# A change to a kernel

A Trainium2 kernel in raw Bass. Each change is traced through the code before it is run; then its result is given, and at the end why.

## The inputs

From the reference program:

~~~python
kernel_name = 'mk_gnn_resnorm_d4_gnn_r8_f4ad85'
~~~

The reference program's inputs, by name, type and shape:

~~~text
x: float32 [1250, 512]
src: int32 [40000]
dst: int32 [40000]
edge_attr_32: float32 [40000, 32]
edge_attr_4: float32 [40000, 4]
edge_attr_96: float32 [40000, 96]
L0_gnn_W1: float32 [608, 1024]
L0_gnn_b1: float32 [1024]
L0_gnn_W2: float32 [1024, 1024]
L0_gnn_b2: float32 [1024]
L0_gnn_W3: float32 [1024, 512]
L0_gnn_b3: float32 [512]
L0_gnn_gamma: float32 [512]
L0_gnn_beta: float32 [512]
L1_gnn_W_pre0: float32 [128, 128]
L1_gnn_b_pre0: float32 [128]
L1_gnn_W_pre1: float32 [128, 128]
L1_gnn_W_nd0: float32 [128, 128]
L1_gnn_b_nd0: float32 [128]
L1_gnn_W_nd1: float32 [128, 128]
L1_gnn_W_g1: float32 [256, 256]
L1_gnn_b_g1: float32 [256]
L1_gnn_W_g2: float32 [256, 256]
L1_gnn_b_g2: float32 [256]
L1_gnn_W_f1: float32 [32, 32]
L1_gnn_W_f2: float32 [32, 512]
L1_gnn_W_s1: float32 [384, 32]
L1_gnn_W_s2: float32 [32, 512]
L1_gnn_W_o0: float32 [128, 128]
L1_gnn_b_o0: float32 [128]
L1_gnn_W_o1: float32 [128, 128]
L2_gnn_W_l: float32 [512, 512]
L2_gnn_b_l: float32 [512]
L2_gnn_W_r: float32 [512, 512]
L2_gnn_gamma: float32 [512]
L2_gnn_beta: float32 [512]
L3_gnn_Wq: float32 [2, 512, 512]
L3_gnn_bq: float32 [2, 512]
L3_gnn_Wk: float32 [2, 512, 512]
L3_gnn_Wv: float32 [2, 512, 512]
L3_gnn_Wo: float32 [2, 512, 512]
L3_gnn_bo: float32 [2, 512]
L3_gnn_W1: float32 [2, 256, 512]
L3_gnn_b1: float32 [2, 256]
L3_gnn_W2: float32 [2, 512, 256]
L3_gnn_b2: float32 [2, 512]
L3_gnn_g1: float32 [2, 512]
L3_gnn_beta1: float32 [2, 512]
L3_gnn_g2: float32 [2, 512]
L3_gnn_beta2: float32 [2, 512]
L3_gnn_ln_g: float32 [512]
L3_gnn_ln_b: float32 [512]
~~~

## The kernel

This version passes the check below. Parts that the changes do not touch are left out, as marked.

~~~python
from contextlib import ExitStack
import concourse.bass as bass
from concourse import mybir
P = 128
NODES, EDGES, D = 1250, 40000, 512
TILES = -(-NODES // P)
COLS = TILES * P
LAST = NODES - (TILES - 1) * P
SUB = 4
GROUP = SUB * P
GROUPS = (EDGES + TILES * (GROUP - 1)) // GROUP
GROUPS += -GROUPS % 4
EP = 125
EF = EDGES // EP
SLOTS = 4
CHUNK = 16
EA96, EA32, EA4 = 96, 32, 4
C_OTHER, C_KEY, REC = 132, 133, 136
CHUNKS = ((0, 512), (512, 512), (1024, 256))
BANK = 512
EPS = 1e-5
# ... lines 22 to 27 stand in the diff
I32 = mybir.dt.int32
ALU = mybir.AluOpType
ACT = mybir.ActivationFunctionType
AX = mybir.AxisListType
class Steps:
    def __init__(self, engine, sem, base=0):
        self.engine, self.sem, self.base, self.n = engine, sem, base, 0
    def done(self, ins):
        ins.then_inc(self.sem, 1)
        self.n += 1
    def settle(self):
        self.engine.wait_ge(self.sem, self.base + self.n)
class Core:
    def __init__(self, nc, ctx, a):
        self.nc, self.ctx, self.a = nc, ctx, a
        self.psum = ctx.enter_context(nc.psum_tensor("psum", [P, 8, BANK], F32))
        self.names = 0
    def sem(self, name):
        return self.ctx.enter_context(self.nc.semaphore(name))
    def keep(self, name, shape, dt=F32):
        return self.ctx.enter_context(self.nc.sbuf_tensor(name, shape, dt))
class Turn:
    def __init__(self, rnd, slot, slots, count):
        self.round, self.slot = rnd + slot // slots, slot % slots
# ... lines 52 to 54 left out
        self.two = self.slot % 2
# ... lines 56 to 59 left out
def in_turn(engine, step, ahead, behind, slots, count, peeled):
    def at(rnd, slot):
# ... lines 62 to 65 left out
        for slot in range(slots):
# ... lines 67 to 73 left out
def sort_edges(k):
    nc, a = k.nc, k.a
    with ExitStack() as ctx:
        def sb(name, shape, dt=F32):
            return ctx.enter_context(nc.sbuf_tensor(name, shape, dt))
        key_i = sb("key_i", [EP, EF], I32)
        other_i = sb("other_i", [EP, EF], I32)
        other_f = sb("other_f", [EP, EF])
        tile_i = sb("tile_i", [EP, EF], I32)
        tile_f = sb("tile_f", [EP, EF])
        key_f = sb("key_f", [EP, EF])
        local = sb("local", [EP, EF])
        ones = sb("ones", [EP, EF])
        member = sb("member", [EP, TILES, EF])
        rank = sb("rank", [EP, TILES, EF])
        total = sb("total", [EP, TILES])
        before = sb("before", [EP, EP])
        every = sb("every", [EP, EP])
        cnt_i = sb("cnt_i", [EP, TILES], I32)
        grp_i = sb("grp_i", [EP, TILES], I32)
        grp = sb("grp", [EP, TILES])
        grp_end = sb("grp_end", [EP, TILES])
        grp_start = sb("grp_start", [EP, TILES])
        offset = sb("offset", [EP, TILES])
        group_no = sb("group_no", [EP, GROUPS])
        group_tile = sb("group_tile", [EP, GROUPS])
        slot_f = sb("slot_f", [EP, EF])
        slot_i = sb("slot_i", [EP, EF], I32)
        blank = sb("blank", [P, SUB, REC])
        stage = [sb(f"stage{b}", [EP, CHUNK, REC]) for b in range(2)]
        index = [sb(f"index{b}", [EP, CHUNK], I32) for b in range(2)]
# ... lines 105 to 111 stand in the diff
        totals_ready = k.sem("totals_ready")
        offsets_summed = k.sem("offsets_summed")
        blank_ready = k.sem("blank_ready")
        blanked = k.sem("blanked")
        features_in = [k.sem(f"features_in{b}") for b in range(2)]
        staged = [k.sem(f"staged{b}") for b in range(2)]
        k.scattered = [k.sem(f"scattered{b}") for b in range(2)]
        picked = k.sem("picked")
        split_act, split_dve = k.sem("split_act"), k.sem("split_dve")
        hot_ready, hot_used, sums_out = k.sem("hot_ready"), k.sem("hot_used"), k.sem("sums_out")
# ... lines 122 to 129 stand in the diff
                chunk(1, i, False, False)
            chunk(0, rounds - 1, False, False)
            chunk(1, rounds - 1, False, True)
        with nc.Block() as block:
            @block.sync
            def _(sp):
                sp.dma_start(key_i[:], a["src"].rearrange("(p f) -> p f", p=EP)).then_inc(ends_loaded, 16)
                sp.dma_start(other_i[:], a["dst"].rearrange("(p f) -> p f", p=EP)).then_inc(ends_loaded, 16)
                sp.wait_ge(blank_ready, 1)
                sp.dma_start(k.records.rearrange("(g p t) c -> p g (t c)", p=P, t=SUB),
                             blank[:].rearrange("p t c -> p (t c)")[:, None, :]
                             .broadcast_to([P, GROUPS, SUB * REC])).then_inc(blanked, 16)
# ... lines 142 to 144 left out
                def fetch(b, i, first, last):
                    at = bass.ds((2 * i + b) * CHUNK, CHUNK)
                    if not first:
                        sp.wait_ge(split_dve, 2 * (2 * i + b) - 2)
                        sp.wait_ge(k.scattered[b], i * 16 * CHUNK)
                    sp.dma_start(stage[b][:, :, 0:EA96], ea96[:, at]).then_inc(features_in[b], 16)
                    sp.dma_start(stage[b][:, :, EA96:EA96 + EA32], ea32[:, at]).then_inc(features_in[b], 16)
                    sp.dma_start(stage[b][:, :, EA96 + EA32:C_OTHER], ea4[:, at]).then_inc(features_in[b], 16)
                chunks(sp, fetch)
            @block.gpsimd
            def _(pool):
# ... lines 156 to 168 left out
                st.done(nc.gpsimd.affine_select(out=k.ident[:], in_=k.ident[:], compare_op=ALU.not_equal, fill=1.0,
                                                base=0, pattern=[[-1, P]], channel_multiplier=1))
                st.settle()
                def scatter(b, i, first, last):
# ... lines 173 to 175 left out
                    for f in range(CHUNK):
                        nc.gpsimd.indirect_dma_start(
                            k.records[:, :], bass.IndirectOffsetOnAxis(ap=index[b][:, f:f + 1], axis=0),
                            stage[b][:, f, :], None).then_inc(k.scattered[b], 16)
# ... lines 180 to 200 stand in the diff
                    n = 2 * i + b
                    act.wait_ge(features_in[b], 48 * i + 48)
                    if not first:
                        act.wait_ge(hot_used, (n - 1) * CHUNK)
                    nc.scalar.activation(parts[b][:, 0], stage[b][:, :, 0:EA96], ACT.Copy).then_inc(split_act, 1)
                    act.wait_ge(split_dve, 2 * n + 1)
                    nc.scalar.activation(parts[b][:, 1], rest[:], ACT.Copy).then_inc(split_act, 1)
                chunks(act, split)
                act.wait_ge(hot_used, EF)
                nc.scalar.activation(k.sums_t[:], ps_sums[:, 0:COLS], ACT.Copy).then_inc(sums_out, 1)
            @block.vector
            def _(dve):
# ... lines 213 to 215 left out
                st.done(v.memset(ones[:], 1.0))
                st.settle()
                v.memset(blank[:, :, C_KEY:C_KEY + 1], -1.0).then_inc(blank_ready, 1)
# ... lines 219 to 269 stand in the diff
                    v.tensor_copy(index[b][:], slot_i[:, at])
# ... lines 271 to 288 stand in the diff
        def sb(name, shape, dt=F32):
            return ctx.enter_context(nc.sbuf_tensor(name, shape, dt))
        counts = sb("counts", [P, TILES * COLS])
        record = [sb(f"record{b}", [P, SUB, REC]) for b in range(SLOTS)]
        other_f = [sb(f"other_col{b}", [P, SUB]) for b in range(2)]
        key_hot = [sb(f"key_hot{b}", [P, SUB, P], BF16) for b in range(2)]
        other_hot = [sb(f"other_wide{t}", [P, COLS], BF16) for t in range(SUB)]
        cleared = k.sem("cleared")
        rec_in = [k.sem(f"rec_in{b}") for b in range(SLOTS)]
        key_ready, other_float, other_ready = k.sem("key_ready"), k.sem("other_float"), k.sem("other_ready")
        tile_counted, group_added, counts_out = k.sem("tile_counted"), k.sem("group_added"), k.sem("counts_out")
        ps = [k.psum[:, 4 * b:4 * b + 4, :] for b in range(2)]
        with nc.Block() as block:
            @block.sync
            def _(sp):
                for b in range(2):
                    sp.wait_ge(k.scattered[b], EF // CHUNK // 2 * 16 * CHUNK)
                def fetch(near):
# ... lines 307 to 309 left out
                    if n.reaches(SLOTS):
                        sp.wait_ge(key_ready, n.g - SLOTS + 1)
# ... lines 312 to 315 left out
                sp.wait_ge(group_added, GROUPS)
# ... lines 317 to 357 left out
            def _(dve):
                v = nc.vector
                dve.wait_ge(cleared, 1)
                def other(n, t):
# ... lines 362 to 365 left out
                    v.tensor_scalar(other_hot[t][:], k.node[:], other_f[n.two][:, t:t + 1], None,
                                    ALU.is_equal).then_inc(other_ready, 1)
                def add(n):
# ... lines 369 to 371 left out
                    row_tile = dve.value_load(k.group_tile[0:1, bass.ds(n.g, 1)], min_val=0, max_val=TILES - 1)
# ... lines 373 to 382 left out
def copy_to(k, act, out, in_):
    if act:
        return k.nc.scalar.activation(out, in_, ACT.Copy)
    return k.nc.vector.tensor_copy(out, in_)
# ... lines 387 to 399 left out
def through_banks(k, count, fill, drain, needs=()):
# ... lines 401 to 427 left out
def flip(k, tiles, pieces, out, needs=()):
    piece, wide = pieces
    batches = [(t, j, min(4, wide - j)) for t in range(tiles) for j in range(0, wide, 4)]
    def fill(n, bank):
        t, j, w = batches[n]
        for i in range(w):
            x = piece(t, j + i)
            last = k.nc.tensor.transpose(bank[0:x.shape[1], i * P:(i + 1) * P], x, k.ident[:])
        return last
# ... lines 437 to 441 left out
def features_out(k, outs, terms, finish, needs=()):
    def fill(n, bank):
        j, (c0, cw) = n // len(CHUNKS), CHUNKS[n % len(CHUNKS)]
        ts = terms(j)
        for i, (w, x) in enumerate(ts):
            last = k.nc.tensor.matmul(bank[:, 0:cw], w, x[:, c0:c0 + cw], start=i == 0, stop=i == len(ts) - 1)
        return last
    def drain(act, n, bank):
        j, (c0, cw) = n // len(CHUNKS), CHUNKS[n % len(CHUNKS)]
# ... lines 451 to 454 left out
def measured(k, count, fill, drain, piece, stats, needs=(), meanwhile=None):
# ... lines 456 to 527 left out
def batch_normed(k, outs, terms, combine, x, scale, shift, needs=()):
    k.names += 1
    with k.nc.sbuf_tensor(f"stats{k.names}", [P, outs, len(CHUNKS), 6], F32) as stats:
        def where(n):
            return n // len(CHUNKS), CHUNKS[n % len(CHUNKS)]
        def fill(n, bank):
            j, (c0, cw) = where(n)
            ts = terms(j)
            for i, (w, act) in enumerate(ts):
                last = k.nc.tensor.matmul(bank[:, 0:cw], w, act[:, c0:c0 + cw], start=i == 0, stop=i == len(ts) - 1)
            return last
# ... lines 539 to 544 left out
        measured(k, outs * len(CHUNKS), fill, drain, piece, lambda n: stats[:, n // len(CHUNKS), n % len(CHUNKS)], needs)
        apply_norm(k, x, stats, NODES, scale, shift)
def rows_normed(k, fill, drain, x, needs=(), meanwhile=None):
    k.names += 1
    with k.nc.sbuf_tensor(f"stats{k.names}", [P, TILES, 1, 6], F32) as stats:
        measured(k, TILES, fill, drain, lambda t: x[:, t], lambda t: stats[:, t, 0], needs, meanwhile)
        apply_norm(k, x, stats, D)
def row_products(k, terms):
    def fill(n, bank):
        ts = terms(n)
        for i, (x, w, at) in enumerate(ts):
            last = k.nc.tensor.matmul(bank[:, at], x, w, start=i == 0 or ts[i - 1][2] != at,
                                      stop=i == len(ts) - 1 or ts[i + 1][2] != at)
        return last
# ... lines 559 to 587 left out
def mlp_weights(k, scope):
    a = k.a
    def sb(name, shape):
        return scope.enter_context(k.nc.sbuf_tensor(name, shape, F32))
# ... lines 592 to 600 left out
def mlp_layer(k, weights):
    nc, a = k.nc, k.a
    with ExitStack() as ctx:
        def sb(name, shape, dt=F32):
            return ctx.enter_context(nc.sbuf_tensor(name, shape, dt))
# ... lines 606 to 627 left out
def split3(k, v, st, src, parts, rest):
    st.done(v.tensor_copy(parts[0], src))
    st.settle()
    st.done(v.tensor_tensor(rest, src, parts[0], ALU.subtract))
    st.settle()
    st.done(v.tensor_copy(parts[1], rest))
    st.settle()
    st.done(v.tensor_tensor(parts[2], rest, parts[1], ALU.subtract))
    st.settle()
def tensor_nodes(k, ctx):
    nc, a = k.nc, k.a
    outer = ctx
# ... lines 640 to 648 stand in the diff
            return ctx.enter_context(nc.sbuf_tensor(name, shape, dt))
        wp0, wp1, wn0, wn1 = (sb(n, [P, P]) for n in ("wp0", "wp1", "wn0", "wn1"))
# ... lines 651 to 663 stand in the diff
                 (wg1[:], weight(a["L1_gnn_W_g1"])), (wg2[:], weight(a["L1_gnn_W_g2"])),
                 (bg1[:], columns(a["L1_gnn_b_g1"])), (bg2[:], columns(a["L1_gnn_b_g2"])),
                 (ws1[:], weight(a["L1_gnn_W_s1"]))]
# ... lines 667 to 682 stand in the diff
            @block.vector
# ... lines 684 to 694 stand in the diff
                for r, first, second in ((0, 0, None), (1, 0, 1), (2, 0, 1), (3, 2, None)):
                    rows = slice(32 * r, 32 * r + 32)
                    st.done(v.tensor_copy(k.mix[rows, :, 0], part[rows, first]))
                    if second:
                        st.done(v.tensor_copy(k.mix[rows, :, 1], part[rows, second]))
                st.settle()
        def planar(t, j):
            return k.x[:, t, 0:P] if j == 0 else k.x[:, t, P + j - 1:D:3]
        flip(k, TILES, (planar, 4), lambda j, w, t: xp[:, j:j + w, t * P:(t + 1) * P])
# ... lines 704 to 711 stand in the diff
        with nc.Block() as block:
            @block.sync
            def _(sp):
                sp.dma_start(k.p1_d.rearrange("(t p) c -> p t c", p=P), p1[:, :, 0:384]).then_inc(k.tables, 16)
                sp.wait_ge(k.tables, 16)
            @block.vector
            def _(dve):
                st = Steps(dve, s2)
# ... lines 720 to 726 stand in the diff
        s3, s4 = k.sem("norms_summed"), k.sem("norms_rooted")
        with nc.Block() as block:
# ... lines 729 to 733 left out
            def _(dve):
                v = nc.vector
                st = Steps(dve, s3)
                st.done(v.tensor_tensor(hid[:, 0], xp[:, 1], xp[:, 1], ALU.mult))
# ... lines 738 to 747 left out
        with nc.Block() as block:
# ... lines 749 to 752 left out
            def _(dve):
                dve.wait_ge(s5, 1)
                nc.vector.tensor_tensor(hid[:], hid[:], sig[:], ALU.mult).then_inc(s6, 1)
# ... lines 756 to 759 left out
        with nc.Block() as block:
            @block.vector
            def _(dve):
                nc.vector.tensor_tensor(xp[:, 1:4], xp[:, 1:4], gate[:][:, None, :].broadcast_to([P, 3, COLS]),
                                        ALU.mult).then_inc(s7, 1)
# ... lines 765 to 773 left out
def paired(engine, front, back):
    rounds = GROUPS // 2
# ... lines 776 to 788 left out
def edge_hidden(k):
    nc = k.nc
    with ExitStack() as ctx:
        def sb(name, shape, dt=F32):
            return ctx.enter_context(nc.sbuf_tensor(name, shape, dt))
        record = [sb(f"rec_h{b}", [P, SUB, REC]) for b in range(SLOTS)]
        source = [sb(f"source{b}", [P, SUB, 384]) for b in range(SLOTS)]
        hot = [sb(f"hot{b}", [P, SUB, P], BF16) for b in range(2)]
        hot_t = [sb(f"hot_t{b}", [P, GROUP], BF16) for b in range(2)]
        attr_t = [sb(f"attr_t{b}", [EA32, GROUP]) for b in range(2)]
# ... lines 799 to 808 stand in the diff
        hot_ready, flipped, hot_copied = k.sem("h_hot"), k.sem("h_flipped"), k.sem("h_hot_copied")
        attr_copied = k.sem("h_attr_copied")
        target_out, multiplied, summed = k.sem("h_target"), k.sem("h_multiplied"), k.sem("h_summed")
        ip_flipped, ip_copied = k.sem("h_ip_flipped"), k.sem("h_ip_copied")
        begun, hidden_in, soft, hidden_out = k.sem("h_begun"), k.sem("h_in"), k.sem("h_soft"), k.sem("h_out")
        cast, rest_out = k.sem("h_cast"), k.sem("h_rest")
        halved = k.sem("h_halved")
        k.stored = stored
        ps_hot = k.psum[:, 0].bitcast(BF16)[:, 0:GROUP]
# ... lines 818 to 824 stand in the diff
                def fetch(n):
                    if n.reaches(SLOTS):
                        sp.wait_ge(flipped, n.g - SLOTS + 1)
                        sp.sem_inc(k.sp_ready, 1)
                        sp.wait_ge(source_in[n.slot], 64 * n.round)
                    sp.dma_start(record[n.slot][:], k.records[bass.ds(n.g * GROUP, GROUP), :]
                                 .rearrange("(p t) c -> p t c", p=P)).then_inc(rec_in[n.slot], 16)
                def store(n):
                    sp.wait_ge(cast, 2 * n.g + 2)
# ... lines 834 to 840 stand in the diff
                        fetch(near(3))
                    if near(-3).exists():
# ... lines 843 to 845 left out
            def _(pool):
                nc.gpsimd.memset(half[:], 0.5).then_inc(halved, 1)
                def gather(near):
                    n = near(0)
                    pool.wait_ge(rec_in[n.slot], 16 * n.round + 16)
                    if n.reaches(SLOTS):
                        pool.wait_ge(multiplied, (n.g - SLOTS + 1) * SUB)
# ... lines 853 to 861 left out
            def _(pe):
# ... lines 863 to 881 left out
                def ip_flips(n):
# ... lines 883 to 885 left out
                    for t in range(SUB):
                        last = nc.tensor.transpose(ps_ip[:, t * P:(t + 1) * P], ip[n.two][:, t], k.ident[:])
                    last.then_inc(ip_flipped, 1)
                def begin_hidden(n, row_tile):
# ... lines 890 to 903 stand in the diff
                        pe.wait_ge(hot_copied, here.g + 1)
                        row_tile = pe.value_load(k.group_tile[0:1, bass.ds(here.g, 1)], min_val=0, max_val=TILES - 1)
                        target(here, row_tile, 0)
                        target(here, row_tile, 1)
# ... lines 908 to 911 left out
                    if here.exists():
                        target(here, row_tile, 2)
                    if behind.exists():
                        end_hidden(behind)
                    if here.exists():
                        target(here, row_tile, 3)
                        begin_hidden(here, row_tile)
                over_groups(pe, step, 1, 1)
            @block.scalar
            def _(act):
                s = nc.scalar
                s.preload_act_table_set("natural_log_exp_and_others")
                act.wait_ge(halved, 1)
                def soften(n):
# ... lines 926 to 932 stand in the diff
                    s.activation(size[:], size[:], ACT.Ln, scale=0.5, bias=half[:, 0:1]).then_inc(soft, 1)
                def copy_ip(n):
                    act.wait_ge(ip_flipped, n.g + 1)
                    if n.reaches(1):
                        act.wait_ge(hidden_in, n.g)
                    s.activation(ip_t[:], ps_ip, ACT.Copy).then_inc(ip_copied, 1)
                def cast_part(n, j):
                    if j == 0:
                        act.wait_ge(hidden_out, n.g + 1)
                        if n.reaches(SLOTS):
# ... lines 943 to 945 left out
                    s.activation(parts[n.slot][:, j], hidden[:], ACT.Copy).then_inc(cast, 1)
                def copy_hot(n):
# ... lines 948 to 950 left out
                    s.activation(hot_t[n.two][:], ps_hot, ACT.Copy).then_inc(hot_copied, 1)
                def copy_attr(n):
                    s.activation(attr_t[n.two][:], ps_attr, ACT.Copy).then_inc(attr_copied, 1)
# ... lines 954 to 969 left out
            def _(dve):
# ... lines 971 to 979 left out
                def multiply(n, t):
# ... lines 981 to 986 left out
                    v.tensor_tensor(prod[t % 2][:], ps_target[t % 2].rearrange("p (m u) -> p m u", m=3),
                                    source[n.slot][:, t].rearrange("p (m u) -> p m u", m=3),
                                    ALU.mult).then_inc(multiplied, 1)
                def sum_up(n, t):
# ... lines 991 to 994 left out
                    v.tensor_reduce(ip[n.two][:, t], prod[t % 2][:].rearrange("p m u -> p u m"), AX.X,
                                    ALU.add).then_inc(summed, 1)
                def join(n):
# ... lines 998 to 1004 stand in the diff
                    if j:
                        dve.wait_ge(rest_out, 2 * n.g + 1)
                    v.tensor_tensor(hidden[:] if j == 0 else parts[n.slot][:, 2], hidden[:], parts[n.slot][:, j],
                                    ALU.subtract).then_inc(rest_out, 1)
# ... lines 1009 to 1030 left out
def edge_messages(k, summed_x):
    nc = k.nc
    with ExitStack() as ctx:
        def sb(name, shape, dt=F32):
# ... lines 1035 to 1041 stand in the diff
        z = [sb(f"z{b}", [P, P]) for b in range(2)]
        vz = [sb(f"vz{b}", [P, P]) for b in range(2)]
        message = [sb(f"message{t}", [P, 4, P]) for t in range(SUB)]
        second = [sb(f"second{t}", [P, 3, P]) for t in range(SUB)]
        rec_in = [k.sem(f"m_rec_in{b}") for b in range(SLOTS)]
        stack_in = [k.sem(f"m_stack_in{b}") for b in range(SLOTS)]
        source_in = [k.sem(f"m_source_in{b}") for b in range(SLOTS)]
# ... lines 1049 to 1057 left out
        def at(near, t):
            return near(t // SUB), t % SUB
        with nc.Block() as block:
            @block.sync
            def _(sp):
                for b in range(SLOTS):
                    sp.wait_ge(k.stored[b], GROUPS // SLOTS * 64)
                def fetch(near):
# ... lines 1066 to 1068 left out
                    if n.reaches(SLOTS):
                        sp.wait_ge(sent, (n.g - SLOTS + 1) * SUB)
                        sp.sem_inc(k.sp_ready, 1)
                        sp.wait_ge(source_in[n.slot], 64 * n.round)
# ... lines 1073 to 1081 stand in the diff
            @block.gpsimd
            def _(pool):
                def gather(n, t):
                    if t == 0:
                        pool.wait_ge(rec_in[n.slot], 16 * n.round + 16)
                        if n.reaches(SLOTS):
                            pool.wait_ge(message_ready, (n.g - SLOTS + 1) * SUB)
                            pool.wait_ge(v_ready, (n.g - SLOTS + 1) * SUB)
# ... lines 1090 to 1095 left out
                def one_hot(n, t):
# ... lines 1097 to 1099 left out
                    nc.gpsimd.tensor_scalar(hot[n.two][:, t], k.lane[:], record[n.slot][:, t, C_KEY:C_KEY + 1],
                                            None, ALU.is_equal).then_inc(hot_ready, 1)
                def scalar_message(n, t):
# ... lines 1103 to 1108 left out
                    nc.gpsimd.tensor_tensor(vz[t % 2][:], w[t % 2][:, 1], source[n.slot][:, t, 0:P],
                                            ALU.mult).then_inc(v_ready, 1)
# ... lines 1111 to 1120 left out
            def _(pe):
                def mix(n, t):
                    e = n.g * SUB + t
                    if t == 0:
                        pe.wait_ge(stack_in[n.slot], 64 * n.round + 64)
                    if n.reaches(1) or t >= 2:
                        pe.wait_ge(outer_done, e - 1)
# ... lines 1128 to 1134 stand in the diff
                    e = n.g * SUB + t
                    pe.wait_ge(hot_ready, e + 1)
# ... lines 1137 to 1139 left out
                    nc.tensor.matmul(ps_sum[n.two], hot[n.two][:, t], message[t][:].rearrange("p q u -> p (q u)"),
                                     start=t == 0, stop=False)
                    pe.wait_ge(second_ready, e + 1)
                    nc.tensor.matmul(ps_sum[n.two][:, P:D], hot[n.two][:, t], second[t][:].rearrange("p q u -> p (q u)"),
# ... lines 1144 to 1189 left out
            def _(dve):
                v = nc.vector
                dve.wait_ge(own_in, 16)
                def tile(n, t):
# ... lines 1194 to 1205 left out
                    v.tensor_tensor(wt[:], left[t % 2][:], ps_s[t % 2], ALU.mult).then_inc(outer_done, 1)
# ... lines 1207 to 1218 left out
                def add(n):
# ... lines 1220 to 1224 left out
                    v.tensor_tensor(here, here, ps_sum[n.two], ALU.add).then_inc(added, 1)
# ... lines 1226 to 1234 left out
def tensor_output(k, summed_x):
    nc, a = k.nc, k.a
    with ExitStack() as ctx:
        def sb(name, shape, dt=F32):
            return ctx.enter_context(nc.sbuf_tensor(name, shape, dt))
# ... lines 1240 to 1255 left out
def mean_layer(k, next_weights):
    nc, a = k.nc, k.a
    with ExitStack() as ctx:
        def sb(name, shape, dt=F32):
            return ctx.enter_context(nc.sbuf_tensor(name, shape, dt))
# ... lines 1261 to 1305 left out
class AttentionWeights:
    def __init__(self, k, scope):
        def sb(name, shape):
            return scope.enter_context(k.nc.sbuf_tensor(name, shape, F32))
# ... lines 1310 to 1331 left out
def row_flips(k, h):
    def fill(t, bank):
        for j in range(4):
            last = k.nc.tensor.transpose(bank[:, j * P:(j + 1) * P], h[:, j, t * P:(t + 1) * P], k.ident[:])
        return last
    return fill
def attention(k, qt, kt, vr, agg, loaded, loads):
    nc = k.nc
    with ExitStack() as ctx:
        k.names += 1
        names = k.names
        def sb(name, shape, dt=F32):
            return ctx.enter_context(nc.sbuf_tensor(f"{name}_{names}", shape, dt))
# ... lines 1345 to 1355 left out
        scored, masked, negated, raised = sem("scored"), sem("masked"), sem("negated"), sem("raised")
# ... lines 1357 to 1366 left out
        with nc.Block() as block:
# ... lines 1368 to 1395 left out
            def _(pe):
# ... lines 1397 to 1415 left out
                def mix(n, h):
# ... lines 1417 to 1497 left out
def attention_layers(k, w):
    nc, a = k.nc, k.a
    with ExitStack() as ctx:
        def sb(name, shape, dt=F32):
            return ctx.enter_context(nc.sbuf_tensor(name, shape, dt))
# ... lines 1503 to 1514 left out
        for layer in range(2):
            with nc.Block() as block:
                @block.vector
                def _(dve):
                    dve.wait_ge(w.front_in, w.n_front)
                    nc.vector.tensor_scalar(small["bq"][:], small["bq"][:], DH ** -0.5, None, ALU.mult).then_inc(scaled, 1)
# ... lines 1521 to 1572 left out
def program(nc, a, out, stop=99):
    with ExitStack() as ctx:
# ... lines 1575 to 1579 left out
        k.node = k.keep("node", [P, COLS], F16)
        k.ident = k.keep("ident", [P, P])
        k.ident_b = k.keep("ident_b", [P, P], BF16)
        k.group_tile = k.keep("group_tile_i", [P, GROUPS], I32)
        k.sums_t = k.keep("sums_t", [EA96, COLS])
        k.ones = k.keep("ones_row", [P, P])
        k.x = k.keep("x_rows", [P, TILES, D])
# ... lines 1587 to 1590 left out
        k.norm_n = k.root_n = 0
        k.p1_d = nc.dram_tensor("p1_d", [COLS, 384], F32).ap()
# ... lines 1593 to 1599 stand in the diff
        with nc.Block() as block:
            @block.gpsimd
            def _(pool):
                nc.gpsimd.memset(k.x[:, TILES - 1], 0.0).then_inc(x_cleared, 1)
                nc.gpsimd.memset(k.ones[:], 1.0).then_inc(x_cleared, 1)
# ... lines 1605 to 1611 left out
        def show(name, ap, dt=F32):
            dbg.append((nc.dram_tensor(name, list(ap.shape), dt, kind="ExternalOutput").ap(), ap))
# ... lines 1614 to 1644 left out
        with ExitStack() as tensor_layer:
# ... lines 1646 to 1651 left out
            if stop == 4:
                d = k.sem("w")
                with nc.Block() as block:
                    @block.sync
                    def _(sp):
                        for b in range(SLOTS):
                            sp.wait_ge(k.stored[b], GROUPS // SLOTS * 64)
# ... lines 1659 to 1705 left out
~~~

## The check

Each version is built for the chip and then run in the instruction-level simulator with its race detector on. The run must end, and the outputs must be finite and agree with the reference within bounds. A version can fail by a data race, a semaphore race, a deadlock, NaN or inf, wrong values, a read of memory that it has not written, or a refusal by the build. The simulator fills memory that was never written with NaN and refuses most reads of bytes that still belong to an earlier tile.

## Change 1, to the kernel above

~~~diff
--- before.py
+++ after.py
@@ -22,6 +22,8 @@
 HEADS, DH = 8, 64
 FF = 256
 FAR = -1.0e30
+HID = 64
+PAD = 3 * HID
 F32 = mybir.dt.float32
 F16 = mybir.dt.float16
 BF16 = mybir.dt.bfloat16
@@ -105,7 +107,7 @@
         parts = [sb(f"attr_parts{b}", [EP, 3, CHUNK, EA96], BF16) for b in range(2)]
         other_c = [sb(f"other_c{b}", [EP, CHUNK]) for b in range(2)]
         rest = sb("attr_rest", [EP, CHUNK, EA96])
-        hot = [sb(f"other_hot{b}", [EP, COLS], BF16) for b in range(4)]
+        hot = [sb(f"other_hot{f}", [EP, COLS], BF16) for f in range(CHUNK)]
         ends_loaded = k.sem("ends_loaded")
         masks_ready = k.sem("masks_ready")
         sorting = k.sem("sorting")
@@ -122,8 +124,10 @@
         ps_before, ps_every = k.psum[0:EP, 0, 0:TILES], k.psum[0:EP, 1, 0:TILES]
         ps_sums = k.psum[0:EA96, 2:5].rearrange("p c n -> p (c n)")
         rounds = EF // CHUNK // 2
-        def chunks(engine, chunk):
+        def chunks(engine, chunk, between=None):
             chunk(0, 0, True, False)
+            if between:
+                between()
             chunk(1, 0, True, False)
             with engine.Fori(1, rounds - 1) as i:
                 chunk(0, i, False, False)
@@ -180,21 +184,22 @@
                 chunks(pool, scatter)
             @block.tensor
             def _(pe):
-                pe.wait_ge(masks_ready, 8)
-                pe.wait_ge(totals_ready, 1)
-                nc.tensor.matmul(ps_before, before[:], total[:], start=True, stop=True)
-                nc.tensor.matmul(ps_every, every[:], total[:], start=True, stop=True).then_inc(offsets_summed, 1)
+                def sum_totals():
+                    pe.wait_ge(masks_ready, 8)
+                    pe.wait_ge(totals_ready, 1)
+                    nc.tensor.matmul(ps_before, before[:], total[:], start=True, stop=True)
+                    nc.tensor.matmul(ps_every, every[:], total[:], start=True, stop=True).then_inc(offsets_summed, 1)
                 def add_up(b, i, first, last):
                     pe.wait_ge(split_dve, 2 * (2 * i + b) + 2)
                     for f in range(CHUNK):
                         pe.wait_ge(hot_ready, (2 * i + b) * CHUNK + f + 1)
                         for j in range(3):
                             for c0, cw in CHUNKS:
-                                mm = nc.tensor.matmul(ps_sums[:, c0:c0 + cw], parts[b][:, j, f], hot[f % 4][:, c0:c0 + cw],
+                                mm = nc.tensor.matmul(ps_sums[:, c0:c0 + cw], parts[b][:, j, f], hot[f][:, c0:c0 + cw],
                                                       start=first and b == 0 and f == 0 and j == 0,
                                                       stop=last and f == CHUNK - 1 and j == 2)
                         mm.then_inc(hot_used, 1)
-                chunks(pe, add_up)
+                chunks(pe, add_up, sum_totals)
             @block.scalar
             def _(act):
                 def split(b, i, first, last):
@@ -219,51 +224,8 @@
                 dve.wait_ge(masks_ready, 8)
                 st.done(v.tensor_copy(k.ident_b[:], k.ident[:]))
                 dve.wait_ge(ends_loaded, 32)
-                st.done(v.tensor_scalar(tile_i[:], key_i[:], 7, None, ALU.arith_shift_right))
-                st.done(v.tensor_copy(key_f[:], key_i[:]))
-                st.done(v.tensor_copy(other_f[:], other_i[:]))
-                st.settle()
-                st.done(v.tensor_copy(tile_f[:], tile_i[:]))
-                st.settle()
-                st.done(v.scalar_tensor_tensor(local[:], tile_f[:], -float(P), key_f[:], ALU.mult, ALU.add))
-                for b in range(TILES):
-                    st.done(v.tensor_scalar(member[:, b], tile_f[:], float(b), None, ALU.is_equal))
-                st.settle()
-                for b in range(TILES):
-                    st.done(v.tensor_tensor_scan(rank[:, b], ones[:], member[:, b], 0.0, ALU.mult, ALU.add))
-                st.settle()
-                v.tensor_copy(total[:], rank[:, :, EF - 1]).then_inc(totals_ready, 1)
-                dve.wait_ge(offsets_summed, 1)
-                st.done(v.tensor_scalar(cnt_i[:], ps_every, float(GROUP - 1), None, ALU.add))
-                st.settle()
-                st.done(v.tensor_scalar(grp_i[:], cnt_i[:], GROUP.bit_length() - 1, None, ALU.arith_shift_right))
-                st.settle()
-                st.done(v.tensor_copy(grp[:], grp_i[:]))
-                st.settle()
-                st.done(v.tensor_tensor_scan(grp_end[:], ones[:, 0:TILES], grp[:], 0.0, ALU.mult, ALU.add))
-                st.settle()
-                st.done(v.tensor_tensor(grp_start[:], grp_end[:], grp[:], ALU.subtract))
-                st.settle()
-                st.done(v.scalar_tensor_tensor(offset[:], grp_start[:], float(GROUP), ps_before, ALU.mult, ALU.add))
-                st.settle()
-                for b in range(TILES):
-                    st.done(v.scalar_tensor_tensor(rank[:, b], rank[:, b], offset[:, b:b + 1], member[:, b],
-                                                   ALU.add, ALU.mult))
-                st.settle()
-                st.done(v.tensor_reduce(slot_f[:], rank[:].rearrange("p b f -> p f b"), AX.X, ALU.add))
-                st.settle()
-                st.done(v.tensor_scalar(slot_i[:], slot_f[:], -1.0, None, ALU.add))
-                st.done(v.tensor_scalar(group_tile[:], group_no[:], grp_start[:, 1:2], None, ALU.is_ge))
-                st.settle()
-                for b in range(2, TILES):
-                    st.done(v.scalar_tensor_tensor(group_tile[:], group_no[:], grp_start[:, b:b + 1], group_tile[:],
-                                                   ALU.is_ge, ALU.add))
-                    st.settle()
-                st.done(v.tensor_copy(k.group_tile[0:EP, :], group_tile[:]))
-                st.settle()
-                def fill(b, i, first, last):
-                    n = 2 * i + b
-                    at = bass.ds(n * CHUNK, CHUNK)
+                def add_keys(b, i, first):
+                    at = bass.ds((2 * i + b) * CHUNK, CHUNK)
                     dve.wait_ge(features_in[b], 48 * i + 48)
                     if first:
                         st.done(v.memset(stage[b][:, :, C_KEY + 1:REC], 0.0))
@@ -271,18 +233,72 @@
                     v.tensor_copy(stage[b][:, :, C_OTHER:C_OTHER + 1].bitcast(I32),
                                   other_i[:, at].unsqueeze(2)).then_inc(staged[b], 1)
                     v.tensor_copy(stage[b][:, :, C_KEY:C_KEY + 1], local[:, at].unsqueeze(2)).then_inc(staged[b], 1)
-                    v.tensor_copy(other_c[b][:], other_f[:, at]).then_inc(picked, 1)
+                def use_features(b, i, first):
+                    n = 2 * i + b
+                    v.tensor_copy(other_c[b][:], other_f[:, bass.ds(n * CHUNK, CHUNK)]).then_inc(picked, 1)
+                    dve.wait_ge(features_in[b], 48 * i + 48)
                     dve.wait_ge(split_act, 2 * n + 1)
                     v.tensor_tensor(rest[:], stage[b][:, :, 0:EA96], parts[b][:, 0], ALU.subtract).then_inc(split_dve, 1)
                     dve.wait_ge(split_act, 2 * n + 2)
                     v.tensor_tensor(parts[b][:, 2], rest[:], parts[b][:, 1], ALU.subtract).then_inc(split_dve, 1)
                     dve.wait_ge(picked, n + 1)
                     for f in range(CHUNK):
-                        if not (first and b == 0 and f < 4):
-                            dve.wait_ge(hot_used, n * CHUNK + f - 3)
-                        v.tensor_scalar(hot[f % 4][:], k.node[0:EP, :], other_c[b][:, f:f + 1], None,
+                        if not (first and b == 0):
+                            dve.wait_ge(hot_used, (n - 1) * CHUNK + f + 1)
+                        v.tensor_scalar(hot[f][:], k.node[0:EP, :], other_c[b][:, f:f + 1], None,
                                         ALU.is_equal).then_inc(hot_ready, 1)
-                chunks(dve, fill)
+                st.done(v.tensor_scalar(tile_i[:], key_i[:], 7, None, ALU.arith_shift_right))
+                st.done(v.tensor_copy(key_f[:], key_i[:]))
+                st.done(v.tensor_copy(other_f[:], other_i[:]))
+                st.settle()
+                use_features(0, 0, True)
+                st.done(v.tensor_copy(tile_f[:], tile_i[:]))
+                st.settle()
+                st.done(v.scalar_tensor_tensor(local[:], tile_f[:], -float(P), key_f[:], ALU.mult, ALU.add))
+                for b in range(TILES):
+                    st.done(v.tensor_scalar(member[:, b], tile_f[:], float(b), None, ALU.is_equal))
+                st.settle()
+                for b in range(TILES):
+                    st.done(v.tensor_tensor_scan(rank[:, b], ones[:], member[:, b], 0.0, ALU.mult, ALU.add))
+                st.settle()
+                v.tensor_copy(total[:], rank[:, :, EF - 1]).then_inc(totals_ready, 1)
+                use_features(1, 0, True)
+                dve.wait_ge(offsets_summed, 1)
+                st.done(v.tensor_scalar(cnt_i[:], ps_every, float(GROUP - 1), None, ALU.add))
+                st.settle()
+                st.done(v.tensor_scalar(grp_i[:], cnt_i[:], GROUP.bit_length() - 1, None, ALU.arith_shift_right))
+                st.settle()
+                st.done(v.tensor_copy(grp[:], grp_i[:]))
+                st.settle()
+                st.done(v.tensor_tensor_scan(grp_end[:], ones[:, 0:TILES], grp[:], 0.0, ALU.mult, ALU.add))
+                st.settle()
+                st.done(v.tensor_tensor(grp_start[:], grp_end[:], grp[:], ALU.subtract))
+                st.settle()
+                st.done(v.scalar_tensor_tensor(offset[:], grp_start[:], float(GROUP), ps_before, ALU.mult, ALU.add))
+                st.settle()
+                for b in range(TILES):
+                    st.done(v.scalar_tensor_tensor(rank[:, b], rank[:, b], offset[:, b:b + 1], member[:, b],
+                                                   ALU.add, ALU.mult))
+                st.settle()
+                st.done(v.tensor_reduce(slot_f[:], rank[:].rearrange("p b f -> p f b"), AX.X, ALU.add))
+                st.settle()
+                st.done(v.tensor_scalar(slot_i[:], slot_f[:], -1.0, None, ALU.add))
+                st.done(v.tensor_scalar(group_tile[:], group_no[:], grp_start[:, 1:2], None, ALU.is_ge))
+                st.settle()
+                for b in range(2, TILES):
+                    st.done(v.scalar_tensor_tensor(group_tile[:], group_no[:], grp_start[:, b:b + 1], group_tile[:],
+                                                   ALU.is_ge, ALU.add))
+                    st.settle()
+                st.done(v.tensor_copy(k.group_tile[0:EP, :], group_tile[:]))
+                st.settle()
+                def fill(b, i, first, last):
+                    add_keys(b, i, first)
+                    use_features(b, i, first)
+                add_keys(0, 0, True)
+                add_keys(1, 0, True)
+                with dve.Fori(1, rounds) as i:
+                    fill(0, i, False, False)
+                    fill(1, i, False, False)
 def count_edges(k, loaded, loads):
     nc = k.nc
     with ExitStack() as ctx:
@@ -640,9 +656,9 @@
     def keep(name, shape, dt=F32):
         return outer.enter_context(nc.sbuf_tensor(name, shape, dt))
     k.p1_parts = keep("p1_parts", [P, TILES * 3 * 384], BF16)
-    k.ph_parts = keep("ph_parts", [P, TILES * 3 * P], BF16)
-    k.hid_f = keep("hid_f", [EA32, P])
-    k.hid_s = keep("hid_s", [P, P])
+    k.ph_parts = keep("ph_parts", [P, TILES * 3 * PAD], BF16)
+    k.hid_f = keep("hid_f", [EA32, PAD])
+    k.hid_s = keep("hid_s", [P, PAD])
     k.mix = keep("mix", [P, 2, 2, D], BF16)
     with ExitStack() as ctx:
         def sb(name, shape, dt=F32):
@@ -651,13 +667,13 @@
         bp0, bn0 = sb("bp0", [P, 1]), sb("bn0", [1, P])
         wg1, wg2, bg1, bg2 = sb("wg1", [P, 2, 256]), sb("wg2", [P, 2, 256]), sb("bg1", [P, 2]), sb("bg2", [P, 2])
         ws1 = sb("ws1", [P, 3, 32])
-        wsum = sb("wsum", [P, P])
+        wsum = sb("wsum", [P, HID])
         mixf = sb("mixf", [P, 2, D])
         part = sb("part", [P, 3, 2, D], BF16)
         rest = sb("rest", [P, 2, D])
         xp = sb("xp", [P, 4, COLS])
         p0 = sb("p0", [P, COLS])
-        p1 = sb("p1", [P, TILES, D])
+        p1 = sb("p1", [P, TILES, 384 + HID])
         loaded = k.sem("node_loaded")
         pairs = [(wp0[:], a["L1_gnn_W_pre0"]), (wp1[:], a["L1_gnn_W_pre1"]), (wn0[:], a["L1_gnn_W_nd0"]),
                  (wn1[:], a["L1_gnn_W_nd1"]), (bp0[:], columns(a["L1_gnn_b_pre0"])), (bn0[:], row_of(a["L1_gnn_b_nd0"])),
@@ -667,16 +683,16 @@
         for r in range(4):
             pairs.append((mixf[32 * r:32 * r + 32, 0], a["L1_gnn_W_f2"]))
             pairs.append((mixf[32 * r:32 * r + 32, 1], a["L1_gnn_W_s2"]))
-        pairs.append((k.hid_f[:, 0:32], a["L1_gnn_W_f1"]))
-        pairs.append((k.hid_f[:, 64:96], a["L1_gnn_W_f1"]))
+        pairs.append((k.hid_f[:, HID:HID + 32], a["L1_gnn_W_f1"]))
         n = load(k, loaded, pairs)
         steps, masked = k.sem("node_steps"), k.sem("node_masked")
         with nc.Block() as block:
             @block.gpsimd
             def _(pool):
                 st = Steps(pool, masked)
-                st.done(nc.gpsimd.memset(k.hid_f[:, 32:64], 0.0))
-                st.done(nc.gpsimd.memset(k.hid_f[:, 96:128], 0.0))
+                st.done(nc.gpsimd.memset(k.hid_f[:, 0:HID], 0.0))
+                st.done(nc.gpsimd.memset(k.hid_f[:, HID + 32:PAD], 0.0))
+                st.done(nc.gpsimd.memset(k.ph_parts[:], 0.0))
                 st.done(nc.gpsimd.memset(k.hid_s[:], 0.0))
                 st.done(nc.gpsimd.memset(wsum[:], 0.0))
                 st.done(nc.gpsimd.memset(k.mix[:], 0.0))
@@ -684,11 +700,10 @@
             def _(dve):
                 v = nc.vector
                 dve.wait_ge(loaded, n)
-                dve.wait_ge(masked, 5)
+                dve.wait_ge(masked, 6)
                 st = Steps(dve, steps)
-                for r in (32, 96):
-                    st.done(v.tensor_tensor(wsum[:, r:r + 32], ws1[:, 0], ws1[:, 1], ALU.add))
-                    st.done(v.tensor_scalar(k.hid_s[:, r:r + 32], ws1[:, 2], 1.0 / 3.0, None, ALU.mult))
+                st.done(v.tensor_tensor(wsum[:, 32:HID], ws1[:, 0], ws1[:, 1], ALU.add))
+                st.done(v.tensor_scalar(k.hid_s[:, HID + 32:2 * HID], ws1[:, 2], 1.0 / 3.0, None, ALU.mult))
                 st.done(v.tensor_scalar(mixf[:, 1, 384:512], mixf[:, 1, 384:512], 3.0 ** -0.5, None, ALU.mult))
                 st.settle()
                 split3(k, v, st, mixf[:], [part[:, i] for i in range(3)], rest[:])
@@ -704,8 +719,8 @@
         features_out(k, 1, lambda j: [(wp0[:], xp[:, 0])],
                      lambda act, j, at, ps: add_bias(k, act, p0[:, at], ps, bp0[:, 0:1]))
         rows_out(k, lambda t: [(xp[:, 1 + m, t * P:(t + 1) * P], wp1[:], slice(m * P, m * P + P)) for m in range(3)]
-                 + [(p0[:, t * P:(t + 1) * P], wsum[:], slice(384, 512))],
-                 lambda act, t, ps: copy_to(k, act, p1[:, t], ps))
+                 + [(p0[:, t * P:(t + 1) * P], wsum[:], slice(384, 384 + HID))],
+                 lambda act, t, ps: copy_to(k, act, p1[:, t], ps[:, 0:384 + HID]))
         s2 = k.sem("node_split")
         k.tables = k.sem("tables")
         rest2 = sb("rest2", [P, TILES, 384])
@@ -720,7 +735,8 @@
                 pv = k.p1_parts[:].rearrange("p (t i c) -> p t i c", t=TILES, i=3)
                 split3(k, nc.vector, st, p1[:, :, 0:384], [pv[:, :, i] for i in range(3)], rest2[:])
                 pv = k.ph_parts[:].rearrange("p (t i c) -> p t i c", t=TILES, i=3)
-                split3(k, nc.vector, st, p1[:, :, 384:512], [pv[:, :, i] for i in range(3)], rest2[:, :, 0:P])
+                split3(k, nc.vector, st, p1[:, :, 384:384 + HID], [pv[:, :, i, HID:2 * HID] for i in range(3)],
+                       rest2[:, :, 0:HID])
         n1 = sb("n1", [P, COLS])
         hid = sb("hid", [P, 2, COLS])
         gate = sb("gate", [P, COLS])
@@ -799,10 +815,10 @@
         prod = [sb(f"prod{b}", [P, 3, P]) for b in range(2)]
         ip = [sb(f"ip{b}", [P, SUB, P]) for b in range(2)]
         ip_t = sb("ip_t", [P, GROUP])
-        size = sb("size", [64, GROUP])
-        hidden = sb("hidden", [64, GROUP])
-        parts = [sb(f"parts{b}", [64, 3, GROUP], BF16) for b in range(SLOTS)]
-        half = sb("half", [64, 1])
+        size = sb("size", [P, GROUP // 2])
+        hidden = sb("hidden", [P, GROUP // 2])
+        parts = [sb(f"parts{b}", [P, 3, GROUP // 2], BF16) for b in range(SLOTS)]
+        half = sb("half", [P, 1])
         rec_in = [k.sem(f"h_rec_in{b}") for b in range(SLOTS)]
         source_in = [k.sem(f"h_source_in{b}") for b in range(SLOTS)]
         stored = [k.sem(f"h_stored{b}") for b in range(SLOTS)]
@@ -818,7 +834,8 @@
         ps_attr = k.psum[0:EA32, 1]
         ps_target = [k.psum[:, 2 + b, 0:384] for b in range(2)]
         ps_ip = k.psum[:, 4]
-        ps_hid = [k.psum[:, 5 + b] for b in range(2)]
+        ps_hid = [k.psum[:, 5 + b, 0:GROUP // 2] for b in range(2)]
+        halves = [(slice(0, GROUP // 2), HID), (slice(GROUP // 2, GROUP), 0)]
         with nc.Block() as block:
             @block.sync
             def _(sp):
@@ -834,7 +851,7 @@
                     sp.sem_inc(k.sp_ready, 1)
                     sp.wait_ge(rest_out, 2 * n.g + 2)
                     for blk, part in enumerate((2, 0, 1, 0)):
-                        sp.dma_start(k.stack_d[bass.ds(n.g * 256 + blk * 64, 64), :],
+                        sp.dma_start(k.stack_d[bass.ds(n.g * 512 + blk * 128, 128), :],
                                      parts[n.slot][:, part]).then_inc(stored[n.slot], 16)
                 def step(near):
                     if near(3).exists():
@@ -890,14 +907,21 @@
                     pe.wait_ge(attr_copied, n.g + 1)
                     if n.reaches(2):
                         pe.wait_ge(hidden_out, n.g - 1)
-                    nc.tensor.matmul(ps_hid[n.two], k.hid_f[:], attr_t[n.two][:], start=True, stop=False)
+                    for at, w0 in halves:
+                        nc.tensor.matmul(ps_hid[n.two], k.hid_f[:, w0:w0 + P], attr_t[n.two][:, at],
+                                         start=w0 == HID, stop=False)
                     for j in range(3):
-                        last = nc.tensor.matmul(ps_hid[n.two], k.ph_parts[:, bass.ds(row_tile * (3 * P) + j * P, P)],
-                                                hot_t[n.two][:], start=False, stop=False)
+                        for at, w0 in halves:
+                            last = nc.tensor.matmul(ps_hid[n.two],
+                                                    k.ph_parts[:, bass.ds(row_tile * (3 * PAD) + j * PAD + w0, P)],
+                                                    hot_t[n.two][:, at], start=False, stop=False)
                     last.then_inc(begun, 1)
                 def end_hidden(n):
                     pe.wait_ge(ip_copied, n.g + 1)
-                    nc.tensor.matmul(ps_hid[n.two], k.hid_s[:], ip_t[:], start=False, stop=True).then_inc(hidden_in, 1)
+                    for at, w0 in halves:
+                        last = nc.tensor.matmul(ps_hid[n.two], k.hid_s[:, w0:w0 + P], ip_t[:, at],
+                                                start=False, stop=w0 == 0)
+                    last.then_inc(hidden_in, 1)
                 def step(near):
                     here, ahead, behind = near(0), near(1), near(-1)
                     if here.exists():
@@ -926,7 +950,7 @@
                     act.wait_ge(hidden_in, n.g + 1)
                     if n.reaches(1):
                         act.wait_ge(hidden_out, n.g)
-                    s.activation(size[:], ps_hid[n.two][0:64], ACT.Abs).then_inc(soft, 1)
+                    s.activation(size[:], ps_hid[n.two], ACT.Abs).then_inc(soft, 1)
                     act.wait_ge(soft, 3 * n.g + 1)
                     s.activation(size[:], size[:], ACT.Exp, scale=-1.0).then_inc(soft, 1)
                     act.wait_ge(soft, 3 * n.g + 2)
@@ -998,7 +1022,7 @@
                     dve.wait_ge(soft, 3 * n.g + 3)
                     if n.reaches(1):
                         dve.wait_ge(rest_out, 2 * n.g)
-                    v.scalar_tensor_tensor(hidden[:], ps_hid[n.two][0:64], 0.0, size[:], ALU.max, ALU.add
+                    v.scalar_tensor_tensor(hidden[:], ps_hid[n.two], 0.0, size[:], ALU.max, ALU.add
                                            ).then_inc(hidden_out, 1)
                 def take_off(n, j):
                     dve.wait_ge(cast, 2 * n.g + j + 1)
@@ -1035,7 +1059,7 @@
             return ctx.enter_context(nc.sbuf_tensor(name, shape, dt))
         record = [sb(f"rec_m{b}", [P, SUB, REC]) for b in range(SLOTS)]
         source = [sb(f"xsrc{b}", [P, SUB, D]) for b in range(SLOTS)]
-        stack = [sb(f"stack{b}", [P, 2, GROUP], BF16) for b in range(SLOTS)]
+        stack = [sb(f"stack{b}", [P, 2, 2, GROUP // 2], BF16) for b in range(SLOTS)]
         hot = [sb(f"mhot{b}", [P, SUB, P]) for b in range(2)]
         left = [sb(f"left{b}", [P, 4, P]) for b in range(2)]
         w = [sb(f"weights{b}", [P, 4, P]) for b in range(2)]
@@ -1073,9 +1097,9 @@
                     sp.dma_start(record[n.slot][:], k.records[bass.ds(n.g * GROUP, GROUP), :]
                                  .rearrange("(p t) c -> p t c", p=P)).then_inc(rec_in[n.slot], 16)
                     for blk in range(4):
-                        sp.dma_start(stack[n.slot][32 * blk:32 * blk + 32],
-                                     k.stack_d[bass.ds(n.g * 256 + blk * 64, 64), :]
-                                     .rearrange("(s r) c -> r s c", s=2)).then_inc(stack_in[n.slot], 16)
+                        sp.dma_start(stack[n.slot][32 * blk:32 * blk + 32].rearrange("r h s c -> r (h s) c"),
+                                     k.stack_d[bass.ds(n.g * 512 + blk * 128, 128), :]
+                                     .rearrange("(b r) c -> r b c", r=32)).then_inc(stack_in[n.slot], 16)
                 sp.dma_start(summed_x[:].rearrange("p (t c) -> p t c", c=D),
                              k.xs_d.rearrange("(t p) c -> p t c", p=P)).then_inc(own_in, 16)
                 over_groups(sp, fetch, 2, 0)
@@ -1128,7 +1152,7 @@
                     for ps, kind in ((ps_f, 0), (ps_s, 1)):
                         for j in range(2):
                             last = nc.tensor.matmul(ps[t % 2].rearrange("p q u -> p (q u)"),
-                                                    stack[n.slot][:, kind, t * P:(t + 1) * P], k.mix[:, kind, j],
+                                                    stack[n.slot][:, t // 2, kind, (t % 2) * P:(t % 2 + 1) * P], k.mix[:, kind, j],
                                                     start=j == 0, stop=j == 1)
                     last.then_inc(weights_in, 1)
                 def send(n, t):
@@ -1593,7 +1617,7 @@
         k.xs_d = nc.dram_tensor("xs_d", [COLS, D], F32).ap()
         k.by_target_d = nc.dram_tensor("by_target_d", [P, TILES * COLS], F32).ap()
         k.x_d = nc.dram_tensor("x_d", [P, TILES * D], F32).ap()
-        k.stack_d = nc.dram_tensor("stack_d", [GROUPS * 256, GROUP], BF16).ap()
+        k.stack_d = nc.dram_tensor("stack_d", [GROUPS * 512, GROUP // 2], BF16).ap()
         k.x_loaded = k.sem("x_loaded")
         k.pool_ready, k.dve_ready, k.sp_ready = k.sem("pool_ready"), k.sem("dve_ready"), k.sem("sp_ready")
         x_cleared = k.sem("x_cleared")
~~~

### Trace

1. The hunks in order.
- Constants `HID = 64`, `PAD = 192`.
- `sort_edges`: `hot` grows from 4 to 16 tiles of [125, 1280] bf16. `chunks` gains `between`.
- PE: `sum_totals` moves between `chunk(0, 0)` and `chunk(1, 0)`, and `hot[f % 4]` becomes `hot[f]`.
- DVE: `fill` splits into `add_keys` and `use_features`. The latter runs for chunks 0 and 1 inside the sort, and the loop becomes `Fori(1, rounds)`.
- `tensor_nodes`: `ph_parts`, `hid_f` and `hid_s` are padded to 192 columns, `wsum` is 64 wide, `p1` is 448 wide, and `masked` is 6.
- `edge_hidden`: `size`, `hidden` and `parts` become [128, 256]; `ps_hid` holds 256 columns in banks 5 and 6; matmuls are doubled over `halves`.
- `stack_d` is [GROUPS*512, 256]. `stack` is [P, 2, 2, 256], with a new load and a new index.

2. Space in `sort_edges`. EF = 320. Ten [125, 320] 4-byte tiles take 12,800 B, `member` and `rank` 25,600, `stage` 17,408, `parts` 18,432, `rest` 6,144, `hot` 16*2,560 = 40,960, `blank` 2,176, and the rest about 2,500. That is near 126,000 B. The printed keeps (`x` 20,480, `sums_t` 5,120, `node` 2,560, small ones) add about 30,000. The sum lies far below the roughly 208 KiB that the Trainium skill gives as usable in its SBUF page.

3. Does the new PE/DVE order form a cycle? DVE issues `use_features(0, 0, True)` after `other_f` is settled. It copies `other_c[0]` (picked 1), waits `features_in[0]` 48, then `split_act` 1. ACT's `split(0, 0)` needs only `features_in[0]` and gives 1. DVE writes `rest` (split_dve 1), ACT gives split_act 2, and DVE gives split_dve 2 and hot_ready 1 to 16 with no `hot_used` wait. The feature fetch on SP comes after `blank_ready`, which DVE raises earlier. PE in `add_up(0, 0)` waits split_dve 2 and hot_ready f+1, and reaches hot_used 16 without needing `totals_ready`. No cycle so far.

4. Next, DVE gives `totals_ready` before `use_features(1, 0, True)`. There n = 1 waits split_act 3, which ACT's unpeeled-first `split(1, 0)` gives freely, and hot f waits `hot_used` (1-1)*16+f+1 = f+1, coming from `add_up(0, 0)`. PE then runs `sum_totals` (totals already raised) and `add_up(1, 0)`. DVE's `dve.wait_ge(offsets_summed, 1)` follows and is met. Every wait has an earlier giver.

5. Reuse of `hot`: chunk n overwrites hot[f] after hot_used (n-1)*16+f+1, exactly the matmuls of (n-1, f). For n = 2 and f = 15 that is 32; for n = 19 and f = 0 it is 289. `parts[0]` at n = 2: ACT waits hot_used 16, so chunk 0 is consumed; DVE's `parts[b][:, 2]` follows through split_act. `rest` for n+1 is written after split_act 2n+3, beyond ACT's read at 2n+2. `other_c[0]` at n = 2 is rewritten after chunk 1's last hot waited hot_used 16, so chunk 0's hots had finished.

6. Could the copy into `other_c` before the `features_in` wait lose an ordering? It reads `other_f`, settled once, and not the stage. Nothing in it depends on features.

7. `stage` and the keys. `add_keys(0, 0)` now comes after the sort, with `slot_i` and `local` settled. `fetch(0, 1)` needs split_dve 2 and scattered[0] 256; scattering waits on data only `add_keys` provides, so round 1 cannot overwrite early. The lines of the scatter's waits are left out, but the two `staged` increments per chunk are kept. The loop `Fori(1, rounds)` runs i = 1 to 9, the same twenty chunks; `last` was unused on DVE. At i = 9, `features_in` is waited at 480, equal to 10 fetches of 48.

8. PSUM in the sort: `ps_before` and `ps_every` sit in banks 0 and 1, `ps_sums` in 2 to 4. Does `start=True` in `sum_totals`, now inside the open sums group, clear its bits? The Trainium skill's PSUM page limits the clear to the output's own 2 KiB bank, so banks 2 to 4 keep theirs. DVE reads of banks 0 and 1 meet PE writes only in other banks.

9. `tensor_nodes` zeros. Pool's increments are hid_f, hid_f, ph_parts, hid_s, wsum, mix = 6, matching `dve.wait_ge(masked, 6)`. The `hid_f` DMA covers 64:96, the memsets 0:64 and 96:192: disjoint and complete. `hid_s` 96:128 and `wsum` 32:64 are written after that wait. `ph_parts` columns 64:128 are written later by DVE, which has already passed the wait.

10. `rows_out`: `wsum[:]` gives output slice 384:448 in one bank; the drain copies `ps[:, 0:448]` into `p1[:, t]` of 448. Every column read is written. `split3` takes [P, 10, 64] on source, parts and `rest2[:, :, 0:HID]`. Shapes agree. Growth here is 4,352 B kept minus 2,560 and 256 in local tiles, a small amount; the full total cannot be formed.

11. `begin_hidden`. With w0 = 64, columns 64:192 put weights in output rows 0:64 and zeros in 64:128; with w0 = 0, zeros then weights. The moving slices are edges 0:256 and 256:512. So rows 0:64 hold the first half and 64:128 the second. Is the accumulation flag right? Only the first matmul has start; M = 128 covers all four quadrants and 256 columns, and the second adds. The same holds for `ph_parts` and `hid_s`. Largest `ph_parts` end: 9*576+2*192+64+128 = 5,760, the exact width. Zero times finite moving data adds nothing: the moving operands are those already used.

12. Synchronisation: `last` in `begin_hidden` is the sixth bf16 matmul, and `end_hidden` increments on the second. Matmuls complete in program order, which the skill's TensorE page states, so one increment suffices. Stop comes with w0 = 0, the last. Reuse of `ps_hid` still waits hidden_out n.g-1. The next group's bank is the other one.

13. ACT and DVE operands: `size`, `hidden`, `ps_hid[n.two]`, `parts[..][:, j]` are all [128, 256], and `half` is [P, 1], memset whole before `halved`. These tiles shrink by 8,192 B, more than the padding adds.

14. Stored layout: block blk takes 128 rows, f/half 0, s/half 0, f/half 1, s/half 1 in 32s. The load `(b r) c -> r b c` gives b = 2h+s, the destination `(h s)` the same, [32, 4, 256] on both sides. The matmul reads `[t // 2, kind, (t % 2) * P ...]`: t = 3 takes half 1, columns 128:256, which is edge column 384 of the group. Kind 0 is f, as `wsum` 32:64 and `hid_f` first 32 fix it. Last group 87: rows to 88*512, in bounds. Counts 64 per group are unchanged.

15. Weighing: no fault followed. The riskiest new access is the early overwrite of `hot[f]` with the reordered PE, closed by `dve.wait_ge(hot_used, (n - 1) * CHUNK + f + 1)`. Remaining risk lies in unseen lines (space, extra register expressions on PE). The forecast is a pass.

Verdict before the run: it passes the check (chance of passing: 88 in 100).

### Result

The version failed with a data race.

~~~text
RaceCondition: Single-core race (core 0)
WRITE(attr_rest) without proper synchronization with prior op READ(attr_rest) which is DVE instruction #110, but this WRITE is only synchronized with DVE instructions through #109.
Prior Instruction I-1803 : DVE TensorTensor wait:S[split_act]>=R[DVE_tmp_1800] out=[dt.bfloat16@attr_parts0_set+3072:[[4608, 125], [1, 1536]]] in=[dt.float32@attr_rest_set:[[1536, 125], [1, 1536]], dt.bfloat16@attr_parts0_set+1536:[[4608, 125], [1, 1536]]] op=AluOpType.subtract  update:S[split_dve]++1
Current Instruction I-1898 : DVE TensorTensor wait:S[split_act]>=R[DVE_tmp_1895] out=[dt.float32@attr_rest_set:[[1536, 125], [1, 1536]]] in=[dt.float32@stage1_set:[[2176, 125], [136, 16], [1, 96]], dt.bfloat16@attr_parts1_set:[[4608, 125], [1, 1536]]] op=AluOpType.subtract  update:S[split_dve]++1
~~~

## Trying a fix

The message sets the write of `attr_rest` in chunk 1 against chunk 0's second subtract, DVE #110, which reads it; the write is ordered only through #109. Before, hot 15 of chunk n waited `hot_used` n*16+12, and PE's `add_up` gives that only after `split_dve` 2n+2, so that wait also ordered the read. With sixteen tiles, chunk 0 has no such wait and chunk n waits only through (n-1)*16+16, which proves `split_dve` 2n. `split_act` 2n+1 does not help: ACT last waited `split_dve` 2n-1. So `(n - 1) * CHUNK + f + 1`, with its skipped waits, opened the race at every chunk from 1 on. The `rest` write needs `split_dve` 2n. Waiting there keeps the sixteen tiles and their run-ahead; `other_c` stays covered by `hot_used`.

~~~diff
--- before.py
+++ after.py
@@ -238,4 +238,6 @@
                     v.tensor_copy(other_c[b][:], other_f[:, bass.ds(n * CHUNK, CHUNK)]).then_inc(picked, 1)
                     dve.wait_ge(features_in[b], 48 * i + 48)
+                    if not (first and b == 0):
+                        dve.wait_ge(split_dve, 2 * n)
                     dve.wait_ge(split_act, 2 * n + 1)
                     v.tensor_tensor(rest[:], stage[b][:, :, 0:EA96], parts[b][:, 0], ALU.subtract).then_inc(split_dve, 1)
~~~

Before chunk n writes `rest`, exactly 2n increments of `split_dve` have been issued, all earlier in DVE's own order, so the wait is met and covers the prior read. Increment 2n+1 comes after the wait, so no semaphore race or deadlock is added, and no space is used. One more register expression enters the loop. The larger risk is a second fault in the padded hidden layout, whose counts and shapes agreed on recount. Chance of passing: 84 in 100.

The patched version passed the check.

The run confirms that ordering the `rest` write closes the race; the patched version was not run on a chip. The patch keeps all sixteen tiles and adds the ordering that the checker missed. The try's "at every chunk from 1 on" and "in chunk 1 against chunk 0's" are false: `st.settle()` calls on later DVE work cover chunks 1 and 2, and the message's register waits belong to the loop, so the race starts at chunk 3. The try's "One more register expression" is one short: the loop body calls `fill` twice, so the new wait with its computed count stands in it twice.

## Why change 1 failed

The deciding rule comes from the message: program order on the DVE is not enough for the checker, and a wait or an explicit drain must cover the earlier read. Before the change, the first such cover came at f = 4 of the same chunk, through PE.

On a chip (not run) likely only the checker objects: the Trainium skill calls VectorE's queue strict FIFO, and twenty DVE ops stand between read and write.

The trace in hindsight. Step 5 went wrong. It says "`rest` for n+1 is written after split_act 2n+3, beyond ACT's read at 2n+2" and treats ACT as the only reader of `rest`. The DVE's own second subtract reads it too, and that read was never tested.

The same step checked the new `hot_used` wait for the reuse of `hot` and `other_c`. It did not ask what the removed `hot_used` wait of n*16+f-3 had also carried through PE.

Step 15 repeats the error by naming `hot[f]` the riskiest access. The patched version passed, so the run bears out the printed layout and count sums.

To carry over. When deeper buffering loosens a wait on another engine, follow what the old wait implied about the waiting engine's own earlier reads and writes; a single-buffered scratch tile such as `rest` may have depended on it.
